# A change to a kernel

A Trainium2 kernel in raw Bass. Each change is traced through the code before it is run; then its result is given, and at the end why.

## The inputs

From the reference program:

~~~python
kernel_name = 'mk_seq_preln_d4_jaxref_r8_19bf1b'
~~~

The reference program's inputs, by name, type and shape:

~~~text
L0_attn_hidden_states: float32 [4, 1024, 128]
L0_attn_Wq: float32 [128, 128]
L0_attn_bq: float32 [128]
L0_attn_Wk: float32 [128, 128]
L0_attn_bk: float32 [128]
L0_attn_Wv: float32 [128, 128]
L0_attn_bv: float32 [128]
L0_attn_Wo: float32 [128, 128]
L0_attn_bo: float32 [128]
L0_ffn_gate_w: float32 [8, 128]
L0_ffn_w_up: float32 [8, 384, 128]
L0_ffn_w_down: float32 [8, 128, 192]
L0_ffn_sg_gate: float32 [192, 128]
L0_ffn_sg_up: float32 [192, 128]
L0_ffn_sg_down: float32 [128, 192]
L1_attn_w_qkv: float32 [384, 128]
L1_attn_w_o: float32 [128, 128]
L1_ffn_router_w: float32 [8, 128]
L1_ffn_W1: float32 [8, 128, 512]
L1_ffn_b1: float32 [8, 512]
L1_ffn_W2: float32 [8, 512, 128]
L1_ffn_b2: float32 [8, 128]
L2_attn_W_in: float32 [128, 512]
L2_attn_conv_w: float32 [256, 4]
L2_attn_conv_b: float32 [256]
L2_attn_W_x: float32 [256, 96]
L2_attn_W_dt: float32 [64, 256]
L2_attn_b_dt: float32 [256]
L2_attn_A_log: float32 [256, 16]
L2_attn_D: float32 [256]
L2_attn_W_out: float32 [256, 128]
L2_ffn_Wg: float32 [16, 128]
L2_ffn_W1: float32 [16, 128, 128]
L2_ffn_W2: float32 [16, 64, 128]
L2_ffn_Ws1: float32 [128, 256]
L2_ffn_Ws2: float32 [128, 128]
L3_attn_Win: float32 [128, 768]
L3_attn_conv_w: float32 [256, 4]
L3_attn_conv_b: float32 [256]
L3_attn_Wx: float32 [256, 192]
L3_attn_Wdt: float32 [64, 256]
L3_attn_bdt: float32 [256]
L3_attn_A_log: float32 [256, 128]
L3_attn_D: float32 [256]
L3_attn_ln_g: float32 [256]
L3_attn_ln_b: float32 [256]
L3_attn_Wout: float32 [256, 128]
L3_attn_res_scale: float32 [1]
L3_ffn_W_fc: float32 [512, 128]
L3_ffn_W_proj: float32 [128, 512]
~~~

## The kernel

This version passes the check below. Parts that the changes do not touch are left out, as marked.

~~~python
from contextlib import ExitStack
import numpy as np
import concourse.bass as bass
from concourse import mybir
from concourse.alu_op_type import AluOpType as ALU
ACT = mybir.ActivationFunctionType
F32 = mybir.dt.float32
BF16 = mybir.dt.bfloat16
AX = mybir.AxisListType
P = 128
BATCH, SEQ = 4, 1024
TOK = BATCH * SEQ
CH = 512
NCH = TOK // CH
# ... lines 15 to 25 left out
class Stage:
    def __init__(self, nc, name):
        self.nc, self.name, self.ctx, self.sems = nc, name, ExitStack(), []
# ... lines 29 to 31 left out
        for sem in self.sems:
            self.nc.sync.sem_clear(sem)
        self.ctx.close()
    def sb(self, name, shape, dt=F32):
        return self.ctx.enter_context(self.nc.sbuf_tensor(f"{self.name}_{name}", shape, dt))
    def ps(self, name, shape, dt=F32):
        return self.ctx.enter_context(self.nc.psum_tensor(f"{self.name}_{name}", shape, dt))
    def sem(self, name):
        self.sems.append(self.ctx.enter_context(self.nc.semaphore(f"{self.name}_{name}")))
        return self.sems[-1]
class Weights:
    def __init__(self, nc, g, name, items, at=0):
        self.here = g.ctx.enter_context(nc.semaphore(f"{name}_here"))
        self.tiles, self.moves = {}, []
        for key, shape, source in items:
            size = int(np.prod(shape[1:]))
            flat = g.area[0:shape[0], at:at + size]
            names = "abc"[:len(shape) - 1]
            sizes = dict(zip(names[1:], shape[2:]))
            self.tiles[key] = flat if len(shape) == 2 else flat.rearrange(f"p ({' '.join(names)}) -> p {' '.join(names)}", **sizes)
            self.moves.append((self.tiles[key], source))
            at += size
        self.end, self.all = at, 16 * len(items)
    def load(self, sp):
        for tile, source in self.moves:
            sp.dma_start(tile, source, allow_slow_non_contiguous=True).then_inc(self.here, 16)
def chunk(c):
# ... lines 59 to 66 stand in the diff
            self.sq, small = room
        else:
# ... lines 69 to 111 stand in the diff
    def scalar(self, act):
        def square(c):
# ... lines 114 to 120 stand in the diff
            act.activation(self.log[m][rows, :], self.var_ps[m][rows, :], ACT.Ln, bias=self.g.eps[rows, :]).then_inc(self.log_done, 1)
            act.wait_ge(self.log_done, m + 1)
            act.activation(self.inv[m][rows, :], self.log[m][rows, :], ACT.Exp, scale=-0.5).then_inc(self.inv_done, 1)
# ... lines 124 to 141 stand in the diff
    with Stage(nc, "load") as s:
        xin, over = s.sb("xin", [P, NT, P]), s.sb("over", [P, P])
        ps = s.ps("ps", [P, NCH, CH])
# ... lines 145 to 151 stand in the diff
            @block.sync
            def _(sp):
                sp.dma_start(g.ident[:, :], ident).then_inc(const_in, 16)
                for i in range(4):
# ... lines 156 to 159 left out
            def _(pool):
                pool.memset(g.eps[:, :], EPS).then_inc(ready, 1)
                pool.memset(g.ones[:, :], 1.0).then_inc(ready, 1)
                pool.memset(g.mean[:, :], 1.0 / P).then_inc(ready, 1)
                pool.memset(over[:, :], 1.0 / P).then_inc(ready, 1)
                pool.wait_ge(ready, 4)
                pool.wait_ge(const_in, 16)
                pool.tensor_tensor(g.centre[:, :], g.ident[:, :], over[:, :], ALU.subtract).then_inc(ready, 1)
                pool.tensor_copy(g.ident_b[:, :], g.ident[:, :]).then_inc(ready, 1)
                pool.wait_ge(ready, 6)
            @block.tensor
            def _(pe):
                pe.wait_ge(const_in, 16)
                pe.wait_ge(ready, 6)
                for t in range(NT):
                    if t % q == 0:
                        pe.wait_ge(x_in[t // q], 16)
                    mm = pe.transpose(ps[:, t // 4, (t % 4) * P:(t % 4 + 1) * P], xin[:, t, :], g.ident[:, :])
# ... lines 178 to 185 left out
            def _(act):
                act.wait_ge(ready, 6)
                norm.scalar(act)
            @block.vector
            def _(dve):
                for c in range(NCH):
                    dve.wait_ge(turned, c + 1)
                    dve.tensor_copy(g.xT[:, c * CH:(c + 1) * CH], ps[:, c, :]).then_inc(copied, 1)
                dve.wait_ge(copied, NCH)
                norm.vector(dve)
def pair_norm_stage(nc, g, name, tiles, gain):
    src = dst = tiles
    k = len(tiles)
    with Stage(nc, name) as s:
# ... lines 200 to 202 left out
        ps = s.ps("ps", [P, 8, CH])
        bank = lambda i: ps[:, i, :]
        mean_ps, var_ps = [bank(i) for i in range(3)], [bank(3), bank(4)]
        spread = [[bank(i) for i in (5, 6, 7, 0)], [bank(i) for i in (1, 2, 3, 4)]]
        w_ready, mean_ready, centred, squared = (s.sem(x) for x in ("w_ready", "mean_ready", "centred", "squared"))
        var_ready, log_done, inv_done, inv_spread, scaled, table = (
            s.sem(x) for x in ("var_ready", "log_done", "inv_done", "inv_spread", "scaled", "table"))
        cols = lambda c: slice(c * CH, (c + 1) * CH)
        group = lambda q: slice(32 * q, 32 * q + 32)
        with nc.Block() as block:
# ... lines 213 to 216 left out
            def _(pe):
                def mean(c):
                    if c >= 3:
                        pe.wait_ge(centred, k * (c - 2))
# ... lines 221 to 223 left out
                def variance(m):
                    pe.wait_ge(squared, 4 * k * (m + 1))
                    for i in range(k):
                        for q in range(4):
                            mm = pe.matmul(var_ps[m][group(q), :], mean_w[:, 0:32], sq[:, i, cols(4 * m + q)],
                                           start=i == 0, stop=i == k - 1)
                    mm.then_inc(var_ready, 1)
                def broadcast(m):
                    pe.wait_ge(inv_done, m + 1)
                    if m == 0:
                        pe.wait_ge(centred, k * 7)
                    else:
                        pe.wait_ge(centred, k * NCH)
                    for q in range(4):
                        mm = pe.matmul(spread[m][q], g.ident[group(q), 32 * q:32 * q + 1].to_broadcast([32, P]),
                                       inv[group(q), m, :], start=True, stop=True)
                    mm.then_inc(inv_spread, 1)
# ... lines 241 to 250 left out
            def _(dve):
                def scale(m):
                    dve.wait_ge(inv_spread, m + 1)
                    for q in range(4):
                        for i in range(k):
                            x = dst[i][:, cols(4 * m + q)]
                            dve.scalar_tensor_tensor(out=x, in0=x, scalar=gain.tiles["lg"][:, i:i + 1],
                                                     in1=spread[m][q], op0=ALU.mult, op1=ALU.mult).then_inc(scaled, 1)
                for c in range(NCH):
                    dve.wait_ge(mean_ready, c + 1)
                    for i in range(k):
                        dve.tensor_tensor(dst[i][:, cols(c)], src[i][:, cols(c)], mean_ps[c % 3], ALU.subtract).then_inc(centred, 1)
                dve.wait_ge(centred, k * NCH)
# ... lines 264 to 266 left out
                dve.wait_ge(scaled, k * NCH)
            @block.scalar
            def _(act):
                def square(c):
                    for i in range(k):
                        act.wait_ge(centred, k * c + i + 1)
                        act.activation(sq[:, i, cols(c)], dst[i][:, cols(c)], ACT.Square).then_inc(squared, 1)
                def inverse_root(m):
                    act.wait_ge(var_ready, m + 1)
                    act.activation(log[:, m, :], var_ps[m], ACT.Ln, bias=g.eps[:, :]).then_inc(log_done, 1)
                    act.wait_ge(log_done, m + 1)
                    act.activation(inv[:, m, :], log[:, m, :], ACT.Exp, scale=-0.5).then_inc(inv_done, 1)
# ... lines 279 to 286 left out
def store_stage(nc, g, out):
    with Stage(nc, "store") as s:
        y = s.sb("y", [P, NT, P])
        ps = s.ps("ps", [P, NCH, CH])
        turned, copied, stored = s.sem("turned"), s.sem("copied"), s.sem("stored")
# ... lines 292 to 318 left out
def qkv_stage(nc, g, name, w, vsb, stacks, tiles, stored, first_here, rope, ahead):
    qst, kst = tiles
    ITEMS = 2 * NCH
    with Stage(nc, name) as s:
# ... lines 323 to 327 left out
        ps, v_ps = s.ps("ps", [P, 6, CH]), s.ps("v", [P, 2, CH])
# ... lines 329 to 331 left out
        cols = lambda c: slice(c * CH, (c + 1) * CH)
        per = 2 if rope else 1
        bank = lambda k, r: ps[:, 2 * (k % 3) + r, :] if rope else ps[:, k % 6, :]
        hi, mid, lo = (lambda k, i=i: part[:, k % 4, i[k % 2], :] for i in (HI, MID, LO))
        with nc.Block() as block:
# ... lines 337 to 380 left out
            def _(pe):
# ... lines 382 to 390 left out
                for k in range(ITEMS):
# ... lines 392 to 395 left out
                    for r, n in enumerate((("wq", "wqr"), ("wk", "wkr"))[k % 2][:per]):
                        pe.matmul(bank(k, r), wt[n][:, :], g.xn[:, cols(k // 2)], start=True, stop=True).then_inc(prod, 1)
# ... lines 398 to 440 left out
            def _(act):
                def high(k):
# ... lines 443 to 448 left out
                    act.copy(hi(k), full[:, k % 4, :] if rope else bank(k, 0)).then_inc(hi_done, 1)
                def middle(k):
                    act.wait_ge(rest_done, k + 1)
                    act.copy(mid(k), rest[:, k % 4, :]).then_inc(mid_done, 1)
# ... lines 453 to 459 left out
def attention_stage(nc, g, name, vsb, stacks, tiles, stored, first_here, w, den, rden, scale, factor, after, blank):
    with Stage(nc, name) as s:
# ... lines 462 to 472 left out
        st = s.ps("st", [P, 3, CH])
        s1 = s.ps("s1", [P, 2, 2, CH])
        av = s.ps("av", [P, CH])
# ... lines 476 to 486 left out
        s1_moved, pool_step, moved_used = s.sem("s1_moved"), s.sem("pool_step"), s.sem("moved_used")
        LEVELS = 4
        moved = g.area[:, 4608:4608 + 2 * CH].rearrange("p (h t) -> p h t", t=CH)
# ... lines 490 to 496 stand in the diff
        own = lambda cut: cut - (cut > OFF)
        EARLY, LATE = (BATCH - 1) * PAIRS * 4, (NPAIR - 1) * 4
        by_chunk = rden.rearrange("(b h f) t -> b f h t", b=BATCH, f=2)
        cols = lambda c: slice(c * CH, (c + 1) * CH)
        with nc.Block() as block:
# ... lines 502 to 569 left out
            def _(sp):
# ... lines 571 to 579 left out
                def result(b, hp):
                    sp.wait_ge(evac, PAIRS * b + hp + 1)
                    for gr in range(4):
                        r = (2 * hp + gr // 2) * HD
                        sp.dma_start(g.xn[r:r + HD, chunk(2 * b + gr % 2)],
# ... lines 585 to 764 left out
            def _(dve):
# ... lines 766 to 812 left out
                def scale_ctx(c):
                    dve.wait_ge(inv_here[c], 16 if c < NCH - 2 else 48)
                    dve.tensor_tensor(g.xn[:, cols(c)], g.xn[:, cols(c)], rb[:, c, :], ALU.mult).then_inc(ctx_ready, 1)
                def add(c):
                    x, projected = g.xT[:, cols(c)], s1[:, c % 4 // 2, c % 2, :]
                    dve.wait_ge(proj_ready, c + 1)
                    if bo is None:
                        dve.scalar_tensor_tensor(out=x, in0=projected, scalar=factor, in1=x,
                                                 op0=ALU.mult, op1=ALU.add).then_inc(added, 1)
                    else:
                        dve.scalar_tensor_tensor(out=x, in0=projected, scalar=bo[:, :], in1=x,
                                                 op0=ALU.add, op1=ALU.add).then_inc(added, 1)
# ... lines 825 to 843 left out
                dve.wait_ge(added, NCH)
                norm.vector(dve)
def attention(nc, g, name, qkv, out, rope, scale, factor, ahead, after, blank=None):
# ... lines 847 to 849 left out
    stored = [g.ctx.enter_context(nc.semaphore(f"{name}_stored{u}")) for u in range(4)]
    first_here = g.ctx.enter_context(nc.semaphore(f"{name}_first_here"))
    with ExitStack() as kept:
        vsb = kept.enter_context(nc.sbuf_tensor(f"{name}_v", [P, NT, P], F32))
        tiles = [[kept.enter_context(nc.sbuf_tensor(f"{name}_{x}st{u}", [P, SEQ], BF16)) for u in range(4)] for x in "qk"]
# ... lines 855 to 866 left out
class Logits:
    def __init__(self, s, gate, e, banks=None):
        self.gate, self.e = gate, e
        self.gate32, self.rows = s.sb("gate32", [P, 32]), s.sb("gate_rows", [P, 2, CH])
        self.row_ps, self.tok_ps = banks or (s.ps("gate_row", [P, 2, CH]), s.ps("gate_tok", [P, 2, CH]))
        self.padded, self.rows_ready, self.rows_copied, self.logits = (
            s.sem(x) for x in ("padded", "rows_ready", "rows_copied", "logits"))
# ... lines 874 to 877 left out
    def multiply(self, pe, g, between=lambda: None):
        pe.wait_ge(self.padded, 2)
        for m in range(2):
            for q in range(4):
                c = 4 * m + q
                mm = pe.matmul(self.row_ps[32 * q:32 * q + 32, m, :], self.gate32[:, :], g.xn[:, c * CH:(c + 1) * CH],
# ... lines 884 to 891 left out
    def copy_rows(self, act):
        for m in range(2):
            act.wait_ge(self.rows_ready, m + 1)
            act.copy(self.rows[:, m, :], self.row_ps[:, m, :]).then_inc(self.rows_copied, 1)
# ... lines 896 to 903 left out
def mixture_stage(nc, g, name, route, w):
    E = 16
    wide, units = [P, NT, E], 8 * NCH
    with Stage(nc, name) as s:
# ... lines 908 to 912 left out
        held_g, held_u = s.sb("held_g", [P, NCH, CH]), s.sb("held_u", [P, NCH, CH])
        sg, h1, h = s.sb("sg", [P, 2, CH]), s.sb("h1", [P, 5, CH]), s.sb("h", [P, 4, CH])
        share, shared = s.sb("share", [P, 6, CH]), s.sb("shared", [P, 2, CH])
        ps = s.ps("ps", [P, 8, CH])
        gp, up, tps, yp = ps[:, 0:2, :], ps[:, 2:4, :], ps[:, 4:6, :], ps[:, 6:8, :]
# ... lines 918 to 921 left out
        comb_ready, turn_done, turn_copied = s.sem("comb_ready"), s.sem("turn_done"), [s.sem(f"turn_copied{i}") for i in range(2)]
        sent, share_in = [s.sem(f"sent{i}") for i in range(2)], [s.sem(f"share_in{u}") for u in range(6)]
        held_ready, held_done, shared_done = s.sem("held_ready"), s.sem("held_done"), s.sem("shared_done")
# ... lines 925 to 931 stand in the diff
                             turned[32 * j:32 * j + E, half, :].rearrange("r (c p) -> r c p", p=P)).then_inc(sent[half], 16)
        with nc.Block() as block:
            @block.sync
# ... lines 935 to 956 left out
            def _(pe):
                def hold(c):
                    if c >= 2:
                        pe.wait_ge(held_done, 2 * (c - 1))
                    pe.matmul(gp[:, c % 2, :], wg[:, 8, :], g.xn[:, cols(c)], start=True, stop=True)
                    pe.matmul(up[:, c % 2, :], wu[:, 8, :], g.xn[:, cols(c)], start=True, stop=True).then_inc(held_ready, 1)
                def widen(j):
# ... lines 964 to 968 left out
                    pe.matmul(gp[:, j % 2, :], wg[:, t, :], g.xn[:, cols(c)], start=True, stop=True).then_inc(g_ready, 1)
                    if j >= 2:
                        pe.wait_ge(h1_done, j - 1)
                    pe.matmul(up[:, j % 2, :], wu[:, t, :], g.xn[:, cols(c)], start=True, stop=True).then_inc(u_ready, 1)
# ... lines 973 to 1005 left out
            def _(dve):
# ... lines 1007 to 1011 left out
                def first(j):
                    c = j // 8
                    if j % 8 == 0:
# ... lines 1015 to 1017 left out
                        dve.tensor_tensor(shared[:, c % 2, :], held_g[:, c, :], held_u[:, c, :], ALU.mult).then_inc(shared_done, 1)
# ... lines 1019 to 1059 left out
            def _(act):
                def hold(c):
                    act.wait_ge(held_ready, c + 1)
                    act.activation(held_g[:, c, :], gp[:, c % 2, :], ACT.Silu).then_inc(held_done, 1)
                    act.copy(held_u[:, c, :], up[:, c % 2, :]).then_inc(held_done, 1)
# ... lines 1065 to 1091 left out
class Blank:
    PER = 3
    def __init__(self, nc, ctx, zero):
        self.zero = zero
        self.zeroed, self.cleared = (ctx.enter_context(nc.semaphore("f0_" + n)) for n in ("zeroed", "cleared"))
        self.sent = nc.dram_tensor("f0_sent", [PICK_SLOTS, PICK_WIDE], F32, kind="Internal").ap()
        self.by_row = self.sent.rearrange("(i p) d -> p i d", p=P)
        self.all = 16 * (PICK_SLOTS // P // self.PER)
# ... lines 1100 to 1105 left out
class Picked:
    def __init__(self, nc, ctx, blank):
        make = lambda n, shape, dt=F32: ctx.enter_context(nc.sbuf_tensor("f0_" + n, shape, dt))
        self.rows = make("rows", [P, 2 * NT * PICK_WIDE])
        self.slot = make("slot", [P, 2 * NT], mybir.dt.int32)
        self.ends, self.block_k = make("ends", [P, 8]), make("block_k", [P, PICK_BLOCKS])
        self.sent, self.blank = blank.sent, blank
        self.back = nc.dram_tensor("f0_back", [2 * TOK + PICK_SLOTS, P], F32, kind="Internal").ap()
def pick_stage(nc, g, name, w, picked):
    e, most = 8, TOK // PICK_BLOCK
    wide, both = [P, NT, e], [P, 2 * NT, e]
    n_rows = PICK_SLOTS // P
    with Stage(nc, name) as s:
# ... lines 1119 to 1131 left out
        step, turned, copied = (s.sem(x) for x in ("step", "turned", "copied"))
# ... lines 1133 to 1135 left out
        with nc.Block() as block:
# ... lines 1137 to 1149 left out
            def _(pe):
# ... lines 1151 to 1153 left out
                for t in range(NT):
                    if t % 4 == 0 and t >= 8:
                        pe.wait_ge(copied, 2 * (t // 4 - 1))
# ... lines 1157 to 1214 left out
            def _(act):
                found.copy_rows(act)
                def take(c):
                    act.wait_ge(turned, c + 1)
                    for r in range(2):
                        act.copy(rows[:, r, 4 * c:4 * c + 4, 0:P],
                                 tps[:, c % 2, :].rearrange("p (t d) -> p t d", d=P)).then_inc(copied, 1)
# ... lines 1222 to 1242 left out
def pick_glu_stage(nc, g, name, w, picked, ahead):
# ... lines 1244 to 1246 left out
    with Stage(nc, name) as s:
# ... lines 1248 to 1257 left out
        xp, za, zb = s.ps("xp", [P, 2, CH]), s.ps("za", [P, 2, CH]), s.ps("zb", [P, 2, CH])
        rp = s.ps("rp", [P, 2, CH])
        kept = lambda x: g.ctx.enter_context(nc.semaphore(f"{name}_{x}"))
        scattered, r_sent = kept("scattered"), [kept(f"r_sent{u}") for u in range(3)]
        s_ready, s_silu, s_h, s_y, s_added = (s.sem(x) for x in ("s_ready", "s_silu", "s_h", "s_y", "s_added"))
        step, known, w_copied = s.sem("step"), s.sem("known"), s.sem("w_copied")
        x_here, tails_taken = [s.sem(f"x_here{i}") for i in range(4)], s.sem("tails_taken")
# ... lines 1265 to 1271 stand in the diff
        with nc.Block() as block:
            @block.gpsimd
            def _(pool):
                rows = picked.rows[:, :].rearrange("p (t d) -> p t d", d=PICK_WIDE)
# ... lines 1276 to 1301 left out
            def _(pe):
                def shared_up(c):
                    for t in range(2):
                        if c >= 1:
                            pe.wait_ge(s_h, 2 * (c - 1) + t + 1)
                        pe.matmul(za[:, t, :], shared[:, t, :], g.xn[:, cols(c)], start=True, stop=True)
                        pe.matmul(zb[:, t, :], shared[:, 2 + t, :], g.xn[:, cols(c)], start=True, stop=True).then_inc(s_ready, 1)
                def shared_down(c):
                    if c >= 2:
                        pe.wait_ge(s_added, c - 1)
                    for t in range(2):
                        pe.wait_ge(s_h, 2 * c + t + 1)
                        mm = pe.matmul(xp[:, c % 2, :], shared[:, 4 + t, :], h1[:, t, :], start=t == 0, stop=t == 1)
                    mm.then_inc(s_y, 1)
                def turn_x(i):
# ... lines 1317 to 1320 left out
                    for j in range(wide):
                        mm = pe.transpose(xp[:, i % 2, j * P:(j + 1) * P], xs[:, (i // 3) % 4, wide * (i % 3) + j, 0:P],
                                          g.ident[:, :])
                    mm.then_inc(x_turned, 1)
                def up(i):
# ... lines 1326 to 1330 left out
                    pe.matmul(za[:, i % 2, 0:PICK_BLOCK], wb[:, i % ring, 0:P], x, start=True, stop=True)
                    pe.matmul(za[:, i % 2, PICK_BLOCK:CH], wb[:, i % ring, 2 * P:3 * P], x, start=True, stop=True).then_inc(z_ready, 1)
                    pe.matmul(zb[:, i % 2, 0:PICK_BLOCK], wb[:, i % ring, P:2 * P], x, start=True, stop=True).then_inc(z_ready, 1)
                def down(i):
# ... lines 1335 to 1337 left out
                    for j in range(wide):
                        rows = rp[:, i % 2, j * P:(j + 1) * P]
# ... lines 1340 to 1358 left out
                banks = [za[:, 0, :], za[:, 1, :], zb[:, 0, :], zb[:, 1, :]]
                for c in range(NCH):
                    if c % 2 == 0:
                        pe.wait_ge(got_here[c // 2], 32)
                    if c >= 4:
                        pe.wait_ge(o_added, c - 3)
# ... lines 1365 to 1375 left out
            def _(act):
                for c in range(NCH):
                    for t in range(2):
# ... lines 1379 to 1381 left out
                        act.activation(sg1[:, t, :], za[:, t, :], ACT.Silu).then_inc(s_silu, 1)
                def take_weights(i):
# ... lines 1384 to 1386 left out
                    act.copy(wb[:, i % ring, :], own[:, bass.ds(first, per_expert)]).then_inc(w_copied, 1)
# ... lines 1388 to 1391 left out
                for i in range(PICK_BLOCKS):
# ... lines 1393 to 1395 left out
                    act.activation(sg1[:, i % 2, 0:PICK_BLOCK], za[:, i % 2, 0:PICK_BLOCK], ACT.Silu).then_inc(silu_done, 1)
                    act.activation(sg3[:, i % 2, :], za[0:64, i % 2, PICK_BLOCK:CH], ACT.Silu).then_inc(silu_done, 1)
# ... lines 1398 to 1401 left out
            def _(dve):
# ... lines 1403 to 1412 left out
                def shared_add(c):
                    dve.wait_ge(s_y, c + 1)
                    dve.tensor_tensor(g.xT[:, cols(c)], g.xT[:, cols(c)], xp[:, c % 2, :], ALU.add).then_inc(s_added, 1)
# ... lines 1416 to 1463 left out
                banks = [za[:, 0, :], za[:, 1, :], zb[:, 0, :], zb[:, 1, :]]
# ... lines 1465 to 1470 left out
BLOCK = 256
# ... lines 1472 to 1474 left out
class Routed:
    def __init__(self, nc, ctx):
        make = lambda n, shape, dt=F32: ctx.enter_context(nc.sbuf_tensor("f1_" + n, shape, dt))
        self.rows, self.slot = make("rows", [P, NT, WIDE]), make("slot", [P, NT], mybir.dt.int32)
        self.expert = make("expert", [P, BLOCKS], mybir.dt.int32)
        self.ends, self.block_k = make("ends", [P, 8]), make("block_k", [P, BLOCKS])
        self.b1, self.b2 = make("b1c", [P, BLOCKS, 4]), make("b2c", [P, BLOCKS])
        self.sent = nc.dram_tensor("f1_sent", [SLOTS, WIDE], F32, kind="Internal").ap()
        self.back = nc.dram_tensor("f1_back", [TOK + SLOTS, P], F32, kind="Internal").ap()
def top1_stage(nc, g, name, w, routed):
    e, bits = 8, 14
    wide = [P, NT, e]
    with Stage(nc, name) as s:
# ... lines 1488 to 1506 left out
        step, turned, copied = (s.sem(x) for x in ("step", "turned", "copied"))
# ... lines 1508 to 1513 left out
        with nc.Block() as block:
# ... lines 1515 to 1653 left out
            def _(act):
# ... lines 1655 to 1657 left out
                for c in range(NCH):
                    act.wait_ge(turned, c + 1)
                    act.copy(routed.rows[:, 4 * c:4 * c + 4, 0:P],
                             tps[:, c % 2, :].rearrange("p (t d) -> p t d", d=P)).then_inc(copied, 1)
def expert_stage(nc, g, name, w, routed, ahead):
    per, wide = 4, BLOCK // P
    groups = [range(i, min(i + 3, BLOCKS)) for i in range(0, BLOCKS, 3)]
    with Stage(nc, name) as s:
# ... lines 1666 to 1675 left out
        xp, yr_ps = s.ps("xp", [P, 2, CH]), s.ps("yr_ps", [P, 2, CH])
        yp, rp = yr_ps[:, 0, 0:BLOCK], yr_ps[:, 1, 0:BLOCK]
        zp = s.ps("zp", [P, 4, CH])
        kept = lambda x: g.ctx.enter_context(nc.semaphore(f"{name}_{x}"))
        scattered, x_here = kept("scattered"), [s.sem(f"x_here{i}") for i in range(len(groups))]
        x_turned, x_copied = s.sem("x_turned"), s.sem("x_copied")
        z_ready, relu_done, y_ready, y_copied = (s.sem(x) for x in ("z_ready", "relu_done", "y_ready", "y_copied"))
        r_turned, r_copied = s.sem("r_turned"), s.sem("r_copied")
# ... lines 1684 to 1690 stand in the diff
        back = routed.back[0:TOK, :].rearrange("(t p) d -> p t d", p=P)
        at = lambda i: (slice((i % 2) * BLOCK, (i % 2 + 1) * BLOCK))
        with nc.Block() as block:
            @block.gpsimd
# ... lines 1695 to 1730 left out
            def _(pe):
                def turn_x(i):
# ... lines 1733 to 1736 left out
                    for j in range(wide):
                        mm = pe.transpose(xp[:, i % 2, j * P:(j + 1) * P], xs[:, wide * i + j, 0:P], g.ident[:, :])
                    mm.then_inc(x_turned, 1)
                def up(i):
# ... lines 1741 to 1744 left out
                    for t in range(per):
                        pe.matmul(zp[:, 2 * (i % 2) + t // 2, at(t)], wu[:, i % 4, t * P:(t + 1) * P], xt[:, i % 2, :],
# ... lines 1747 to 1756 left out
                def turn_y(i):
# ... lines 1758 to 1760 left out
                    for j in range(wide):
                        mm = pe.transpose(rp[:, j * P:(j + 1) * P], y[:, i % 2, j * P:(j + 1) * P], g.ident[:, :])
# ... lines 1763 to 1773 left out
                for c in range(NCH):
                    pe.wait_ge(got_here[c], 16)
                    if c >= 4:
                        pe.wait_ge(o_added, c - 3)
                    for j in range(4):
                        mm = pe.transpose(zp[:, c % 4, j * P:(j + 1) * P], got[:, 4 * c + j, :], g.ident[:, :])
# ... lines 1780 to 1786 left out
            def _(act):
                def rows(i):
# ... lines 1789 to 1791 left out
                    act.copy(yr[:, i % 3, :, :], rp.rearrange("p (j d) -> p j d", d=P)).then_inc(r_copied, 1)
# ... lines 1793 to 1806 left out
            def _(dve):
# ... lines 1808 to 1829 left out
                def take_x(i):
# ... lines 1831 to 1833 left out
                    dve.tensor_copy(xt[:, i % 2, :], xp[:, i % 2, 0:BLOCK]).then_inc(x_copied, 1)
# ... lines 1835 to 1868 left out
        cols = lambda c: slice(c * CH, (c + 1) * CH)
# ... lines 1870 to 1950 left out
def mamba_dt_stage(nc, g, name, w, xs, dt, bcs, ahead):
    with Stage(nc, name) as s:
# ... lines 1953 to 1958 left out
        xp, vp = s.ps("xp", [96, 2, CH]), s.ps("vp", [P, 3, 2, CH])
# ... lines 1960 to 1965 left out
        cols = lambda c: slice(c * CH, (c + 1) * CH)
        sums_on_pool = lambda c: c % 2 == 0
        with nc.Block() as block:
# ... lines 1969 to 2003 left out
            def _(act):
                def take(c):
                    act.wait_ge(x_ready, c + 1)
                    act.copy(dtl[0:64, cols(c)], xp[0:64, c % 2, :]).then_inc(low_copied, 1)
                    act.copy(bcs[0:32, cols(c)], xp[64:96, c % 2, :]).then_inc(hi_done, 1)
# ... lines 2009 to 2036 left out
            def _(dve):
                for c in range(NCH):
                    dve.wait_ge(hi_done, c + 1)
                    st = lambda i: dve.wait_ge(bc_step, 4 * c + i)
                    if c >= 1:
                        st(0)
                    dve.tensor_tensor(rest[:, :], xp[64:96, c % 2, :], bcs[0:32, cols(c)], ALU.subtract).then_inc(bc_step, 1)
                    st(1)
                    dve.tensor_copy(mid[:, :], rest[:, :]).then_inc(bc_step, 1)
                    st(2)
# ... lines 2047 to 2065 left out
def mamba_scan_stage(nc, g, name, w, xs, dt, bcs, z_dram, ahead):
    with Stage(nc, name) as s:
# ... lines 2068 to 2074 left out
        hc = g.xn[:, :].rearrange("p (k t) -> p k t", t=SEQ)
        dtx, zb = s.sb("dtx", [P, 2, SEQ]), s.sb("zb", [P, 2, SEQ])
        bps, cps, yps = s.ps("bps", [P, 2, 2, CH]), s.ps("cps", [P, 2, CH]), s.ps("yps", [P, 2, CH])
        (sel_ready, a_exp, a_ready, b_ready, c_ready, c_copied, da_done, dtx_done, dbx_done, scan_done,
         hc_done, acc_done, y_used, gated, o_ready, added) = (s.sem(x) for x in (
             "sel_ready", "a_exp", "a_ready", "b_ready", "c_ready", "c_copied", "da_done", "dtx_done",
             "dbx_done", "scan_done", "hc_done", "acc_done", "y_used", "gated", "o_ready", "added"))
        z_in = [s.sem(f"z_in{u}") for u in range(2)]
        zs = z_dram.rearrange("(x p) t -> p x t", p=P)
        both = lambda ps: ps.rearrange("p f t -> p (f t)")
# ... lines 2085 to 2092 stand in the diff
                for weights in ahead:
                    weights.load(sp)
                for q in range(SEGS):
                    if q >= 2:
                        sp.wait_ge(gated, q - 1)
                    sp.dma_start(zb[:, q % 2, :], zs[:, q % 2, span(q)]).then_inc(z_in[q % 2], 16)
            @block.tensor
            def _(pe):
                def accumulate(k):
# ... lines 2102 to 2105 left out
                    for f in range(2):
                        mm = pe.matmul(yps[:, f, :], g.ident[:, :], hc[:, k % 4, f * CH:(f + 1) * CH],
                                       start=n == 0, stop=n == NS - 1)
                    mm.then_inc(acc_done, 1)
                def project(c):
                    pe.wait_ge(gated, 2 * (c // 2) + 2)
                    if c >= 6:
                        pe.wait_ge(added, c - 5)
# ... lines 2114 to 2119 left out
                for k in range(STEPS):
# ... lines 2121 to 2123 left out
                    for f in range(2):
                        mm = pe.matmul(bps[:, k % 2, f, :], sel[:, n:n + 1].to_broadcast([96, P]),
# ... lines 2126 to 2129 left out
                    for f in range(2):
                        mm = pe.matmul(cps[:, f, :], sel[:, NS + n:NS + n + 1].to_broadcast([96, P]),
# ... lines 2132 to 2152 left out
            def _(act):
# ... lines 2154 to 2158 left out
                for k in range(STEPS):
# ... lines 2160 to 2167 left out
                    act.copy(cb[:, k % 2, :], both(cps[:, :, :])).then_inc(c_copied, 1)
                norm.scalar(act)
            @block.vector
            def _(dve):
                def finish(q):
                    x = xs[:, q % 2, span(q)]
                    dve.wait_ge(acc_done, NS * (q + 1))
                    dve.scalar_tensor_tensor(out=x, in0=x, scalar=dcol[:, q % 2:q % 2 + 1], in1=both(yps[:, :, :]),
                                             op0=ALU.mult, op1=ALU.add).then_inc(y_used, 1)
                def add(c):
                    x = g.xT[:, c * CH:(c + 1) * CH]
                    dve.wait_ge(o_ready, c + 1)
                    dve.tensor_tensor(x, x, out_bank(c), ALU.add).then_inc(added, 1)
# ... lines 2181 to 2200 left out
                dve.wait_ge(added, NCH)
                norm.vector(dve)
            @block.gpsimd
            def _(pool):
                def gate(q):
# ... lines 2206 to 2208 left out
                    pool.tensor_tensor(y, y, zb[:, q % 2, :], ALU.mult).then_inc(gated, 1)
# ... lines 2210 to 2229 left out
def ssm_stage(nc, g, name, w, xs, gate):
    with Stage(nc, name) as s:
# ... lines 2232 to 2248 left out
        cols = lambda c: slice(c * CH, (c + 1) * CH)
        both = lambda t: t.rearrange("p f t -> p (f t)")
# ... lines 2251 to 2253 left out
        with nc.Block() as block:
# ... lines 2255 to 2335 left out
            def _(act):
                def c_copy(c):
                    act.wait_ge(c_ready, c + 1)
                    act.copy(cc[:, cols(c)], x3[:, c % 2, :]).then_inc(c_copied, 1)
# ... lines 2340 to 2345 left out
                act.copy(wxt[:, :, :].rearrange("p i d -> p (i d)"), x3[0:64, 0, 0:2 * P]).then_inc(wt_copied, 1)
                for m in range(2):
                    act.wait_ge(rows_ready, m + 1)
                    act.copy(rows[:, m, :], x0[:, m, :]).then_inc(rows_copied, 1)
# ... lines 2350 to 2431 left out
def ssm_out_stage(nc, g, name, w, yn, gate):
    with Stage(nc, name) as s:
        wout, lb, rs = (w.tiles[x] for x in ("wout", "lb", "rs"))
        yg = s.sb("yg", [P, 4, 2, CH])
# ... lines 2436 to 2442 stand in the diff
            def _(dve):
                def weigh(c):
                    if c >= 4:
# ... lines 2446 to 2449 left out
                def add(c):
                    dve.wait_ge(o_ready, c + 1)
                    x = g.xT[:, cols(c)]
                    dve.scalar_tensor_tensor(out=x, in0=ps[:, c % 4, :], scalar=rs[:, :], in1=x, op0=ALU.mult,
                                             op1=ALU.add).then_inc(added, 1)
# ... lines 2455 to 2461 left out
                dve.wait_ge(added, NCH)
# ... lines 2463 to 2467 left out
            def _(pe):
                pe.wait_ge(w.here, w.all)
                for c in range(NCH):
                    if c >= 4:
                        pe.wait_ge(added, c - 3)
                    for i in range(2):
                        pe.wait_ge(gated, 2 * c + i + 1)
                        mm = pe.matmul(ps[:, c % 4, :], wout[:, i, :], yg[:, c % 4, i, :], start=i == 0, stop=i == 1)
# ... lines 2476 to 2481 left out
def spike_stage(nc, g, name, w):
# ... lines 2483 to 2486 left out
    with Stage(nc, name) as s:
# ... lines 2488 to 2491 left out
        zp, yp, cp = s.ps("zp", [P, 3, CH]), s.ps("yp", [P, 2, CH]), s.ps("cp", [P, 2, CH])
        z_ready, relu_done, h_done = (s.sem(x) for x in ("z_ready", "relu_done", "h_done"))
        y_ready, y_copied, stepped, added = (s.sem(x) for x in ("y_ready", "y_copied", "stepped", "added"))
# ... lines 2495 to 2497 left out
        with nc.Block() as block:
            @block.tensor
            def _(pe):
# ... lines 2501 to 2508 left out
                def count(c):
                    pe.wait_ge(spiked, c + 1)
                    if c >= 2:
                        pe.wait_ge(added, c - 1)
# ... lines 2513 to 2517 left out
                for j, (c, t) in enumerate(units):
                    if j >= 3:
                        pe.wait_ge(relu_done, j - 2)
                    pe.matmul(zp[:, j % 3, 0:wide[c]], wfc[:, t, :], g.xn[:, spans[c]], start=True, stop=True).then_inc(z_ready, 1)
# ... lines 2522 to 2529 left out
            def _(act):
                for j, (c, t) in enumerate(units):
                    act.wait_ge(z_ready, j + 1)
                    act.activation(r[:, j % 2, 0:wide[c]], zp[:, j % 3, 0:wide[c]], ACT.Relu).then_inc(relu_done, 1)
                    act.wait_ge(relu_done, j + 1)
                    act.activation(h[:, j % 3, 0:wide[c]], r[:, j % 2, 0:wide[c]], ACT.Square).then_inc(h_done, 1)
                    if t == tiles - 1:
# ... lines 2537 to 2539 left out
                        act.copy(y[:, c % 3, 0:wide[c]], yp[:, c % 2, 0:wide[c]]).then_inc(y_copied, 1)
            @block.vector
            def _(dve):
                def add(c):
                    x = g.xT[:, spans[c]]
                    dve.wait_ge(counted, c + 1)
                    dve.scalar_tensor_tensor(out=x, in0=cp[:, c % 2, 0:wide[c]], scalar=1.0 / steps, in1=x, op0=ALU.mult,
                                             op1=ALU.add).then_inc(added, 1)
# ... lines 2548 to 2572 left out
                dve.wait_ge(added, n_spans)
def build(nc, a, out):
    with ExitStack() as ctx:
# ... lines 2576 to 2578 left out
        g.xT, g.xn = buffer("xT", [P, TOK]), buffer("xn", [P, TOK])
# ... lines 2580 to 2602 left out
            gate0.tiles["before"] = g.area[:, gate0.end:gate0.end + P]
            gate0.moves.append((gate0.tiles["before"], a["f1_before"]))
# ... lines 2605 to 2643 left out
        with nc.sbuf_tensor("m3_xs", [P, 2, TOK], F32) as xs, nc.sbuf_tensor("m3_gate", [P, 2, TOK], F32) as gate:
# ... lines 2645 to 2745 left out
~~~

## The check

Each version is built for the chip and then run in the instruction-level simulator with its race detector on. The run must end, and the outputs must be finite and agree with the reference within bounds. A version can fail by a data race, a semaphore race, a deadlock, NaN or inf, wrong values, a read of memory that it has not written, or a refusal by the build. The simulator fills memory that was never written with NaN and refuses most reads of bytes that still belong to an earlier tile.

## Change 1, to the kernel above

~~~diff
--- before.py
+++ after.py
@@ -59,8 +59,8 @@
     return bass.ds(c * CH, CH)
 class Norm:
     GROUPS = (range(0, 3), range(3, 6), range(6, NCH))
-    def __init__(self, s, g, banks, ready, room=None):
-        self.g, self.ready = g, ready
+    def __init__(self, s, g, banks, ready, room=None, by_dve=()):
+        self.g, self.ready, self.by_dve = g, ready, [*by_dve, 6, 7]
         if room is None:
             room = s.sb("norm", [P, TOK + 6 * CH])
         if isinstance(room, list):
@@ -69,43 +69,49 @@
             self.sq, small = room[:, 0:TOK], room[:, TOK:TOK + 6 * CH]
         self.log = [small[:, m * CH:(m + 1) * CH] for m in range(3)]
         self.inv = [small[:, (3 + m) * CH:(4 + m) * CH] for m in range(3)]
-        self.centre_ps, self.var_ps = banks[0:3], [banks[3], banks[4], banks[0]]
-        self.spread_ps = [[banks[i] for i in group] for group in ((5, 6, 7), (2, 3, 4), (1, 5))]
-        self.centred, self.squared, self.copied, self.var_ready, self.log_done, self.inv_done, self.inv_spread, self.scaled = (
-            s.sem("norm_" + x) for x in ("centred", "squared", "copied", "var_ready", "log_done", "inv_done", "inv_spread", "scaled"))
+        self.centre_ps, self.var_ps = banks[0:3], [banks[3], banks[4], banks[3]]
+        self.spread_ps = [banks[5:8], banks[5:8], [banks[4], banks[2]]]
+        self.centred, self.squared, self.act_copied, self.dve_copied, self.var_ready, self.log_done, self.inv_done, self.inv_spread, self.scaled = (
+            s.sem("norm_" + x) for x in ("centred", "squared", "act_copied", "dve_copied", "var_ready", "log_done", "inv_done",
+                                         "inv_spread", "scaled"))
     def cols(self, c):
         return slice(c * CH, (c + 1) * CH)
+    def wait_copied(self, engine, c):
+        if c in self.by_dve:
+            engine.wait_ge(self.dve_copied, sum(i in self.by_dve for i in range(c + 1)))
+        else:
+            engine.wait_ge(self.act_copied, sum(i not in self.by_dve for i in range(c + 1)))
     def centre(self, pe, c):
         pe.wait_ge(self.ready, c + 1)
         if c >= 3:
-            pe.wait_ge(self.copied, c - 2)
+            self.wait_copied(pe, c - 3)
         pe.matmul(self.centre_ps[c % 3], self.g.centre[:, :], self.g.xT[:, self.cols(c)], start=True, stop=True).then_inc(self.centred, 1)
         if c == 3:
             self.variance(pe, 0)
         if c == 6:
-            self.variance(pe, 1)
+            self.spread(pe, 0)
     def variance(self, pe, m):
         chunks = self.GROUPS[m]
         pe.wait_ge(self.squared, chunks[-1] + 1)
         if m == 2:
-            pe.wait_ge(self.copied, 7)
+            pe.wait_ge(self.log_done, 1)
         for q, c in enumerate(chunks):
             mm = pe.matmul(self.var_ps[m][32 * q:32 * q + 32, :], self.g.mean[:, :], self.sq[:, self.cols(c)], start=True, stop=True)
         mm.then_inc(self.var_ready, 1)
     def spread(self, pe, m):
         pe.wait_ge(self.inv_done, m + 1)
         if m == 1:
-            pe.wait_ge(self.copied, 6)
+            pe.wait_ge(self.scaled, 3)
         if m == 2:
-            pe.wait_ge(self.copied, NCH)
-            pe.wait_ge(self.scaled, 1)
+            pe.wait_ge(self.log_done, 2)
+            self.wait_copied(pe, 5)
         for q in range(len(self.GROUPS[m])):
             group = slice(32 * q, 32 * q + 32)
             mm = pe.matmul(self.spread_ps[m][q], self.g.ident[group, 32 * q:32 * q + 1].to_broadcast([32, P]),
                            self.inv[m][group, :], start=True, stop=True)
         mm.then_inc(self.inv_spread, 1)
     def finish(self, pe):
-        self.spread(pe, 0)
+        self.variance(pe, 1)
         self.variance(pe, 2)
         self.spread(pe, 1)
         self.spread(pe, 2)
@@ -114,7 +120,7 @@
             act.wait_ge(self.centred, c + 1)
             act.activation(self.sq[:, self.cols(c)], self.centre_ps[c % 3], ACT.Square).then_inc(self.squared, 1)
         def copy(c):
-            act.copy(self.g.xn[:, self.cols(c)], self.centre_ps[c % 3]).then_inc(self.copied, 1)
+            act.copy(self.g.xn[:, self.cols(c)], self.centre_ps[c % 3]).then_inc(self.act_copied, 1)
         def inverse_root(m):
             rows = slice(0, 32 * len(self.GROUPS[m]))
             act.wait_ge(self.var_ready, m + 1)
@@ -124,18 +130,26 @@
         act.preload_act_table_set("natural_log_exp_and_others")
         for c in range(NCH):
             square(c)
-            copy(c)
+            if c not in self.by_dve:
+                copy(c)
             if c == 3:
                 inverse_root(0)
-            if c == 6:
-                inverse_root(1)
+        inverse_root(1)
         inverse_root(2)
     def vector(self, dve):
+        def copy(c):
+            dve.wait_ge(self.centred, c + 1)
+            dve.tensor_copy(self.g.xn[:, self.cols(c)], self.centre_ps[c % 3]).then_inc(self.dve_copied, 1)
+        for c in self.by_dve[:-2]:
+            copy(c)
         for m, chunks in enumerate(self.GROUPS):
-            dve.wait_ge(self.copied, chunks[-1] + 1)
+            if m == 1:
+                copy(6)
+                copy(7)
             dve.wait_ge(self.inv_spread, m + 1)
             for q, c in enumerate(chunks):
                 x = self.g.xn[:, self.cols(c)]
+                self.wait_copied(dve, c)
                 dve.tensor_tensor(x, x, self.spread_ps[m][q], ALU.mult).then_inc(self.scaled, 1)
         dve.wait_ge(self.scaled, NCH)
 def load_stage(nc, g, x, ident, ahead):
@@ -145,7 +159,7 @@
         const_in, x_in = s.sem("const_in"), [s.sem(f"x_in{i}") for i in range(4)]
         turned, copied = s.sem("turned"), s.sem("copied")
         ready = s.sem("ready")
-        norm = Norm(s, g, [ps[:, c, :] for c in range(NCH)], copied)
+        norm = Norm(s, g, [ps[:, c, :] for c in (0, 1, 2, 3, 7, 4, 5, 6)], copied)
         src = x.rearrange("b (t p) d -> p (b t) d", p=P)
         q = NT // 4
         with nc.Block() as block:
@@ -490,7 +504,7 @@
         den_in, inverted, inv_out = s.sem("den_in"), s.sem("inverted"), s.sem("inv_out")
         inv_here = [s.sem(f"inv_here{c}") for c in range(NCH)]
         ctx_ready, proj_ready, added = s.sem("ctx_ready"), s.sem("proj_ready"), s.sem("added")
-        norm = Norm(s, g, [st[:, i, :] for i in range(3)] + [av[:, :]] + [s1[:, i // 2, i % 2, :] for i in range(4)], added,
+        norm = Norm(s, g, [st[:, i, :] for i in range(3)] + [av[:, :]] + [s1[:, i // 2, i % 2, :] for i in (3, 0, 1, 2)], added,
                     pt[:, :, :].rearrange("p k t -> p (k t)"))
         UNITS, CUTS, LEAD, OFF = 32, 16, 10, 3
         OWN = CUTS - 1
@@ -925,7 +939,8 @@
         g_ready, u_ready, silu_done = s.sem("g_ready"), s.sem("u_ready"), s.sem("silu_done")
         h1_done, h_done, y_ready, y_added = (s.sem(x) for x in ("h1_done", "h_done", "y_ready", "y_added"))
         norm = Norm(s, g, [ps[:, i, :] for i in range(8)], y_added, [held_g[:, :, :].rearrange("p c t -> p (c t)"),
-                                                                    held_u[:, 0:6, :].rearrange("p c t -> p (c t)")])
+                                                                    held_u[:, 0:6, :].rearrange("p c t -> p (c t)")],
+                    range(6))
         cols = lambda c: slice(c * CH, (c + 1) * CH)
         def send(engine, half, j):
             engine.dma_start(by_group[j, :, 4 * half:4 * half + 4, :],
@@ -1265,7 +1280,7 @@
         x_turned, x_copied, z_ready, silu_done = (s.sem(x) for x in ("x_turned", "x_copied", "z_ready", "silu_done"))
         h_done, y_ready, r_copied, padded = s.sem("h_done"), s.sem("y_ready"), s.sem("r_copied"), s.sem("padded")
         got_here, o_turned, o_added = [s.sem(f"got_here{c}") for c in range(NCH // 2)], s.sem("o_turned"), s.sem("o_added")
-        norm = Norm(s, g, [xp[:, 0, :], xp[:, 1, :], rp[:, 0, :], rp[:, 1, :], za[:, 0, :], za[:, 1, :], zb[:, 0, :], zb[:, 1, :]], o_added)
+        norm = Norm(s, g, [xp[:, 0, :], xp[:, 1, :], rp[:, 0, :], rp[:, 1, :], zb[:, 1, :], za[:, 0, :], za[:, 1, :], zb[:, 0, :]], o_added)
         sent = picked.sent.rearrange("(i p) d -> p i d", p=P)
         back = picked.back[0:2 * TOK, :].rearrange("(r t p) d -> p r t d", r=2, p=P)
         cols = lambda c: slice(c * CH, (c + 1) * CH)
@@ -1684,7 +1699,7 @@
         to_ready, r_sent = s.sem("to_ready"), [kept(f"r_sent{u}") for u in range(3)]
         got_here = [s.sem(f"got_here{c}") for c in range(NCH)]
         o_turned, o_added = s.sem("o_turned"), s.sem("o_added")
-        norm = Norm(s, g, [xp[:, 0, :], xp[:, 1, :], yr_ps[:, 0, :], yr_ps[:, 1, :]] + [zp[:, i, :] for i in range(4)], o_added,
+        norm = Norm(s, g, [xp[:, 0, :], xp[:, 1, :], yr_ps[:, 0, :], yr_ps[:, 1, :]] + [zp[:, i, :] for i in (3, 0, 1, 2)], o_added,
                     [routed.rows[:, :, :].rearrange("p t d -> p (t d)")[:, 0:TOK],
                      xs[:, :, :].rearrange("p i d -> p (i d)")[:, 0:6 * CH]])
         sent = routed.sent.rearrange("(i p) d -> p i d", p=P)
@@ -2085,8 +2100,8 @@
         span = lambda q: slice(q // 2 * SEQ, (q // 2 + 1) * SEQ)
         out_bank = lambda c: cps[:, c % 2, :] if c < 2 or c >= 6 else bps[:, (c - 2) // 2, c % 2, :]
         room = [da[:, :, :].rearrange("p k t -> p (k t)"), hs[:, :, :].rearrange("p k t -> p (k t)")]
-        norm = Norm(s, g, [yps[:, 0, :], yps[:, 1, :], bps[:, 0, 0, :], bps[:, 0, 1, :], bps[:, 1, 0, :], bps[:, 1, 1, :],
-                           cps[:, 0, :], cps[:, 1, :]], added, room)
+        norm = Norm(s, g, [yps[:, 0, :], yps[:, 1, :], bps[:, 0, 0, :], bps[:, 0, 1, :], cps[:, 1, :], bps[:, 1, 0, :],
+                           bps[:, 1, 1, :], cps[:, 0, :]], added, room, range(2, 6))
         with nc.Block() as block:
             @block.sync
             def _(sp):
@@ -2436,7 +2451,7 @@
         ps = s.ps("ps", [P, 4, CH])
         gated, o_ready, added = (s.sem(x) for x in ("gated", "o_ready", "added"))
         norm_ps = s.ps("norm_ps", [P, 4, CH])
-        norm = Norm(s, g, [norm_ps[:, i, :] for i in range(4)] + [ps[:, i, :] for i in range(4)], added)
+        norm = Norm(s, g, [norm_ps[:, i, :] for i in range(4)] + [ps[:, i, :] for i in (3, 0, 1, 2)], added)
         cols = lambda c: slice(c * CH, (c + 1) * CH)
         with nc.Block() as block:
             @block.vector
~~~

### Trace

**Step 1. The diff in order.**
- `Norm.__init__`: `by_dve` becomes the given chunks plus 6 and 7. `var_ps` becomes banks 3, 4, 3. `spread_ps` becomes banks 5-7, banks 5-7, then 4 and 2. Semaphore `copied` splits into `act_copied` and `dve_copied`.
- `wait_copied`: new helper that counts the copies of one engine up to chunk c.
- `centre`: the reuse wait goes through `wait_copied(pe, c - 3)`. `spread(0)` follows centre 6, and `variance(1)` moves to `finish`.
- `variance(2)` waits on `log_done` 1. `spread(1)` waits on `scaled` 3. `spread(2)` waits on `log_done` 2 and the copy of chunk 5.
- `scalar`: skips copies in `by_dve`; `inverse_root(1)` runs after all squares.
- `vector`: the vector engine makes its own copies from `centre_ps` and waits per chunk before scaling.
- load, attention, pick_glu, expert, mamba and ssm_out reorder their banks. Mixture passes `range(6)` and mamba passes `range(2, 6)`.

**Step 2. Counts of the helper.** The default set is {6, 7}. `wait_copied(pe, 0)` asks `act_copied` 1, chunk 4 asks 5, chunk 5 asks 6. Chunk 6 asks `dve_copied` 1 and chunk 7 asks 2. In mixture every chunk is in the set, so chunk c asks `dve_copied` c+1. In mamba chunks 0 and 1 ask `act_copied` 1 and 2; chunk 2 asks `dve_copied` 1 and chunk 7 asks 6. The copies are issued in ascending order by `self.by_dve[:-2]`, then 6, then 7. The counts match.

**Step 3. Is there a cycle in the default form?** The tensor queue is: centre 0-3, variance 0, centre 4-6, spread 0, centre 7, variance 1, variance 2, spread 1, spread 2. Scalar does squares 0-3 and `inverse_root(0)`, which gives `inv_done` 1. Spread 0 runs, vector scales 0-2 (`scaled` 3), then copies 6 and 7. Variance 1 needs `squared` 6, variance 2 needs `squared` 8, and spread 1 needs `inv_done` 2 and `scaled` 3. All of these come without needing spread 1 first. No cycle here.

**Step 4. Reuse of the later banks.** Bank 3 holds variance 0 and then variance 2. The Ln of m=0 increments `log_done`, which `pe.wait_ge(self.log_done, 1)` covers. Banks 5-7 are read by scales 0-2 before spread 1 (`scaled` 3). Bank 4 is read by Ln m=1 before spread 2 (`log_done` 2). Bank 2 last holds chunk 5: its copy is awaited, and its square is covered by variance 1's `squared` 6. These reuses are ordered.

**Step 5. Do early spreads hit output banks still in use?** Centre 6 waits for `ready` 7.
- Attention: projection 7 sits in s1 index 3. Spread 0 writes s1 0, 1, 2, which held 4, 5, 6 and have been added.
- Load: spread 0 writes banks 4, 5, 6; chunk 7 is in bank 7.
- pick_glu: chunk 7 is in `zb1`, which is norm bank 4. Expert and ssm_out have index 3 there.
- Mamba: `out_bank(7)` is `cps[1]`, norm bank 4; spread 0 uses `bps[1,0]`, `bps[1,1]`, `cps[0]`, holding 4, 5, 6.

Variance 1 comes after centre 7 and its `ready` 8, so bank 4 is free. The reordering is consistent.

**Step 6. Could centre 3 or 5 wait for a vector engine that has not reached `norm.vector`?** Mamba's vector engine enters it after `dve.wait_ge(added, NCH)`. Centre 5 is the first centre to need `dve_copied`. A hang follows only if projection 7 is queued after centre 5. For mixture the same holds for centre 3 and the last outputs. Both interleavings are in left-out lines, so nothing is concluded.

**Step 7. What did the old `copied` wait imply?** Scalar ran `square(c)` and then `copy(c)`, both on the same bank. Waiting for `copied` c-2 before centre c therefore came after the copy, with the square earlier on the same in-order engine. Now a chunk in `by_dve` has its square on scalar and its copy on vector. The vector copy waits only for `dve.wait_ge(self.centred, c + 1)`. It says nothing about `squared`.

**Step 8. Mixture, centre 3.** The bank is `centre_ps[0]`, ps bank 0, holding chunk 0. The waits are `ready` 4 and `dve_copied` 1. Scalar reads bank 0 in `act.activation(self.sq[...], self.centre_ps[c % 3], ACT.Square)` and increments `squared`. Does the tensor engine wait on `squared` before this matmul? `variance(0)`, with `squared` 3, is called after the centre 3 matmul. Earlier centres have no `squared` wait. The matmul may overwrite bank 0 while the square of chunk 0 is reading or has not begun. `y_added` 4 is no order on the norm's own square.

**Step 9. Other trips.** In mixture and mamba, centres 4 and 5 overwrite chunks 1 and 2, covered by variance 0's `squared` 3. Centre 6 overwrites chunk 3 in bank 0, needing `squared` 4. The tensor engine has seen only 3; `dve_copied` for chunk 3 does not help. Centre 7 overwrites chunk 4. Spread 0's `inv_done` 1 follows squares 0-3 on scalar, but not square 4. So mamba has open overwrites at centres 6 and 7, and mixture at 3, 6 and 7. In the default set, the reused chunks 0-4 are all copied by scalar, so this gap is absent.

**Step 10. The two readers.** Scalar's `square(6)` and vector's `copy(6)` both start on `centred` 7 and read all partitions of bank 0. Nothing orders them. The Trainium skill's PSUM page states that two engines on one bank and quadrant at once raise a collision, read against read included. The same applies to chunk 7 in every stage, and to chunks 0-5 in mixture. In the default flow, vector may be held back by scales 0-2, but no wait guarantees that the square is finished.

**Step 11. Legality and data.** `tensor_copy` from fp32 PSUM to SBUF is legal on vector. Scaling waits for each chunk's copy, so `xn` is written before it is read. The output tiling of rows and group sizes 3, 3, 2 fits the `spread_ps` lists.

**Step 12. Weighing.** A hang rests on unseen lines. The missing `squared` order between scalar's read and the tensor engine's overwrite is present on the printed lines for mixture and mamba, and unordered two-engine bank reads occur in every norm. A race detector is forecast to report an unordered access to a PSUM bank.

Verdict before the run: it fails with a data race (chance of passing: 9 in 100).

### Result

The version failed with a data race.

~~~text
PsumBankConflict: PSUM bank conflict (core 0): DVE READ(load_ps) and the earlier Activation READ(load_ps) both use PSUM bank 0, partitions 0-31, and nothing orders them: the earlier instruction is Activation instruction #15 and engine DVE is only synchronized with Activation instructions through #10.
Prior Instruction I-194 : ACT Activation wait:S[load_norm_centred]>=7 out=[dt.float32@load_norm_set+3072:[[7168, 128], [1, 512]]] in=[dt.float32@load_ps_set:[[4096, 128], [1, 512]], 0, 1, 0] func=ActivationFunctionType.Square  update:S[load_norm_squared]++1
Current Instruction I-232 : DVE TensorCopy wait:S[load_norm_centred]>=7 out=[dt.float32@g_xn_set+3072:[[4096, 128], [1, 512]]] in=[dt.float32@load_ps_set:[[4096, 128], [1, 512]]]  update:S[load_norm_dve_copied]++1
~~~

## Why change 1 failed

Another version passed the same check. Against the failing version:

~~~diff
--- before.py
+++ after.py
@@ -138,7 +138,7 @@
         inverse_root(2)
     def vector(self, dve):
         def copy(c):
-            dve.wait_ge(self.centred, c + 1)
+            dve.wait_ge(self.squared, c + 1)
             dve.tensor_copy(self.g.xn[:, self.cols(c)], self.centre_ps[c % 3]).then_inc(self.dve_copied, 1)
         for c in self.by_dve[:-2]:
             copy(c)
~~~

`Norm.scalar` runs `square(c)` for every chunk, while chunks in `by_dve` are now copied by the vector engine. Both engines read `self.centre_ps[c % 3]`. The vector `copy(c)` waits only for `dve.wait_ge(self.centred, c + 1)`, which proves that the matmul wrote the bank but not that scalar has read it.

In the load stage chunk 6 uses bank 0, and both reads start on `centred` 7. By the printed code, scalar's square and copy of chunks 0 to 3, then Ln and Exp of m=0, are ten instructions. `square(4)`, `copy(4)`, `square(5)`, `copy(5)` and `square(6)` follow, the last being #15. The vector engine has seen scalar through #10, by way of `inv_done` 1 and `inv_spread` 1, so I-194 and I-232 are unordered.

The repair line `dve.wait_ge(self.squared, c + 1)` cures this. Scalar increments `squared` when `square(c)` completes, and that square itself waited for `centred` c+1, so nothing is lost. Before the change scalar made both reads, in queue order.

The message sets the rule for this run. The Trainium skill's PSUM page agrees: ScalarE and VectorE reads of one bank and quadrant at the same time were measured to raise `PSUM_COLLISION` and mostly return wrong data. A chip is harmed whenever the two reads overlap (not run).

The trace in hindsight. The forecast was right. Step 10 decided it: `square(6)` and `copy(6)` on bank 0, both released by `centred` 7, exactly the pair reported.

Step 10 is incomplete: besides chunk 7 everywhere and chunks 0 to 5 in mixture, chunks 2 to 5 in mamba are read by both engines too.

The overwrites in steps 8 and 9 are a second fault that no run shows. The passing version does not have it: `dve_copied` now follows `squared`, so `wait_copied` covers both readers.

Step 6 rested on left-out lines. The passing version, whose vector wait is the stricter one, ran to its end, so no hang of that kind occurs in the simulator.

To carry over. When one of two reads of a PSUM bank moves to another engine, check that a wait orders the two readers with each other, and that the signal used to reuse the bank still implies both reads have finished.
